# A change to a kernel

A Trainium2 kernel in raw Bass. Each change is traced through the code before it is run; then its result is given, and at the end why.

## The inputs

From the reference program:

~~~python
kernel_name = 'mk_seq_postln_d1_jaxref_r8_af33ec'
_drawn_inputs = setup_inputs
def setup_inputs(seed: int=0):
    np.random.seed(seed)
    _w = jnp.asarray
    def _L0_attn_setup():
        import jax, jax.numpy as jnp
        import numpy as np
        B, S, D = (4, 512, 128)
        key = jax.random.key(seed)
        ks = jax.random.split(key, 7)
        scale = 1.0 / np.sqrt(D)
        return {'x': jax.random.normal(ks[0], (B, S, D), dtype=jnp.float32), 'W_in': jax.random.normal(ks[1], (D, D), dtype=jnp.float32) * scale, 'W_select': jax.random.normal(ks[2], (D, D), dtype=jnp.float32) * scale, 'W_gate': jax.random.normal(ks[3], (D, D), dtype=jnp.float32) * scale, 'W_out': jax.random.normal(ks[4], (D, D), dtype=jnp.float32) * scale, 'W_delta': jax.random.normal(ks[5], (D, D), dtype=jnp.float32) * scale, 'log_a': jax.random.normal(ks[6], (D,), dtype=jnp.float32) * 0.1}
    _L0_attn_in = _L0_attn_setup()
    def _L0_ffn_setup():
        import jax, jax.numpy as jnp
        import numpy as np
        TOPK = 8
        BN_EPS = 1e-05
        key = jax.random.key(seed)
        ks = jax.random.split(key, 5)
        b, n, d = (2, 128, 128)
        h, nk, kd = (8, 32, 128)
        ne = nk * nk
        scale = 0.02
        return {'inputs': jax.random.normal(ks[0], (b, n, d), jnp.float32), 'gamma': jnp.ones((d,), jnp.float32), 'beta': jnp.zeros((d,), jnp.float32), 'w_q': jax.random.normal(ks[1], (2 * h * kd, d), jnp.float32) * scale, 'keys': jax.random.normal(ks[2], (h, nk, 2, kd), jnp.float32) * scale, 'key_in': jax.random.normal(ks[3], (ne, d), jnp.float32) * scale, 'key_out': jax.random.normal(ks[4], (ne, d), jnp.float32) * scale}
    _L0_ffn_in = _L0_ffn_setup()
    _d = {'L0_attn_x': _L0_attn_in['x'], 'L0_attn_W_in': _L0_attn_in['W_in'], 'L0_attn_W_select': _L0_attn_in['W_select'], 'L0_attn_W_gate': _L0_attn_in['W_gate'], 'L0_attn_W_out': _L0_attn_in['W_out'], 'L0_attn_W_delta': _L0_attn_in['W_delta'], 'L0_attn_log_a': _L0_attn_in['log_a'], 'L0_ffn_gamma': _L0_ffn_in['gamma'], 'L0_ffn_beta': _L0_ffn_in['beta'], 'L0_ffn_w_q': _L0_ffn_in['w_q'], 'L0_ffn_keys': _L0_ffn_in['keys'], 'L0_ffn_key_in': _L0_ffn_in['key_in'], 'L0_ffn_key_out': _L0_ffn_in['key_out']}
    _x0 = _d['L0_attn_x']
    _d['L0_attn_x'] = jax.random.normal(jax.random.fold_in(jax.random.key(seed), 1), (4, 1024, 128), dtype=_x0.dtype)
    del _x0
    return _d
def setup_inputs(seed=0):
    import zlib
    import numpy as np
    out = dict(_drawn_inputs(seed))
    spreads = {'L0_ffn_gamma': (1.0, 0.6), 'L0_ffn_beta': (0.0, 0.8)}
    factors = {'L0_attn_log_a': 7.388,
     'L0_ffn_w_q': 8.0,
     'L0_ffn_keys': 8.0,
     'L0_ffn_key_in': 8.0,
     'L0_ffn_key_out': 8.0}
    for name, (base, spread) in spreads.items():
        noise = np.random.default_rng([zlib.crc32(name.encode()), seed]).standard_normal(out[name].shape)
        drawn = base * np.exp(spread * noise) if base else spread * noise
        out[name] = jnp.asarray(drawn.astype(out[name].dtype))
    for name, factor in factors.items():
        out[name] = (out[name] * factor).astype(out[name].dtype)
    return out
~~~

## The kernel

This version passes the check below. Parts that the changes do not touch are left out, as marked.

~~~python
from contextlib import ExitStack
import concourse.bass as bass
from concourse import mybir
ALU = mybir.AluOpType
ACT = mybir.ActivationFunctionType
AX_X = mybir.AxisListType.X
F32 = mybir.dt.float32
F16 = mybir.dt.float16
U16 = mybir.dt.uint16
U32 = mybir.dt.uint32
I32 = mybir.dt.int32
P = 128
# ... lines 13 to 17 left out
def seqffn_kernel(nc, x, w_in, w_select, w_gate, w_out, w_delta, log_a, gamma, beta, w_q, keys,
                  key_in, key_out, out):
    B, S, D = x.shape
    H, NK, _, KD = keys.shape
    NE = NK * NK
    TOPK = 8
    T = B * S // P
    CH = 4
    CW = CH * P
    NCH = T // CH
    GR = 4
    NG = NCH // GR
    ROW_CH = S // CW
    ROWS = 2 * H
    NCAND = 20
    SL = H * TOPK
    JL, JH = 4, NK // 4
    assert D == P and KD == P and NK == 32 and H == 8 and NE == JH * P and GR % ROW_CH == 0
    x_v = x.rearrange("b (n p) d -> p (b n) d", p=P)
    out_v = out.rearrange("b (n p) d -> p (b n) d", p=P)
    with ExitStack() as ctx:
        def sb(name, shape, dt=F32):
            return ctx.enter_context(nc.sbuf_tensor(name, shape, dt))
        def sem(name):
            return ctx.enter_context(nc.semaphore(name))
        psum = ctx.enter_context(nc.psum_tensor("psum", [P, 8 * 512], F32))
        def bank(i):
            return psum[:, i * 512:(i + 1) * 512]
# ... lines 46 to 53 left out
        nat = sb("nat", [P, 17, P])
        trn = sb("trn", [P, 17, P])
        wq = sb("wq", [P, ROWS, P])
        ko = sb("ko", [P, JH, P])
        msim = sb("msim", [P, ROWS * NK])
        xs = sb("xs", [P, GR, CH, P])
        arena = sb("arena", [P, 27648])
        xT, absd, ex1, lnd, relu, sp, decay, tin, sel, gate, states, outg = (
            arena[:, i * GR * CW:(i + 1) * GR * CW].rearrange("p (k w) -> p k w", k=GR) for i in range(12))
        st1 = sb("st1", [P, T, 6])
        mv1 = sb("mv1", [P, T, 2])
        rstd1 = sb("rstd1", [P, T])
        x1 = sb("x1", [P, T, P])
        x1T = sb("x1T", [P, (T + 4) * P])
        bst = sb("bst", [P, NCH, 6])
# ... lines 69 to 71 left out
        RH = 2 * H
        xn = sb("xn", [P, 2, P])
        sims = sb("sims", [P, 2, ROWS, NK])
        vals = sb("vals", [P, 2, RH, TOPK])
        idx = sb("idx", [P, 2, RH, TOPK], U32)
        ixf = sb("ixf", [P, RH, TOPK])
        iyf = sb("iyf", [P, RH, TOPK])
        cand = sb("cand", [P, RH, NCAND])
        code = sb("code", [P, RH, NCAND])
        top = sb("top", [P, RH, TOPK])
        dif = sb("dif", [P, RH, NCAND])
        ex = sb("ex", [P, RH * NCAND])
        marked = sb("marked", [P, RH, NCAND])
        words = sb("words", [P, 2, RH, NCAND])
        picked = sb("picked", [P, 2, RH, TOPK])
        exk = sb("exk", [P, RH, TOPK])
        zsum = sb("zsum", [P, RH])
        zinv = sb("zinv", [P, RH])
        wk = sb("wk", [P, RH, TOPK])
        codes = sb("codes", [P, 2, 2 * SL], U16)
        lists = sb("lists", [P, 4, 2 * SL], F16)
# ... lines 93 to 95 left out
        gl = arena[:, 4096:8192].rearrange("p (j w) -> p j w", j=JH)
        pt = arena[:, 8192:12288].rearrange("p (j w) -> p j w", j=JH)
        hots = arena[:, 12288:12288 + 7 * HW].bitcast(F16)
        hoty = hots[:, 0:2 * HW].rearrange("p (t k s) -> p t k s", k=NK, s=2)
        hotx = hots[:, 2 * HW:6 * HW].rearrange("p (b t k s) -> p b t k s", b=2, k=NK, s=2)
        hotw = hots[:, 6 * HW:14 * HW].rearrange("p (b w t k s) -> p b w t k s", b=2, w=2, k=NK, s=2)
        zf = nat[:, 0:CH, :]
# ... lines 103 to 108 stand in the diff
        picked16 = picked[:, :, :, :].rearrange("p w h k -> p w (h k)").bitcast(U16).rearrange(
            "p w (k s) -> p w k s", s=2)
# ... lines 111 to 118 stand in the diff
        b_lists = bank(7)[:, 0:256].bitcast(F16)
        names = """passed iota_done ld_w ld_wout ld_keys ld_rest ld_x ld_x0 ld_x1 ld_x2 ld_x3 c_ident c_iota c_misc
            w_trn w_evac m_mm m_evac c_cols c_nega
            xT_mm xT_evac z_delta z_in z_sel z_gate abs_done relu_done e_done ln_done sp_raw sp_done decay_done
            tin_done sel_done gate_done upd_done scan_done gated y1_mm x1_sum st1_done mv1_done sd1 rstd1_done
            nrm x1T_mm x1T_evac bst_done x1_copy bmv_done bsd_done bsd_inv bsc_half bsc_mu bsc_done
# ... lines 125 to 131 stand in the diff
        block = ctx.enter_context(nc.Block())
        def wait(eng, name, value):
            if isinstance(value, int) and value <= 0:
                return
            eng.wait_ge(s[name], value)
        def hold(eng, name, value):
            wait(eng, name, value)
            if not isinstance(value, int):
                eng.sem_inc(s["passed"], 1)
        @block.sync
        def _(sp_eng):
            def group(g):
                for k in range(GR):
                    wait(sp_eng, "xT_mm", g * GR + (k + 1 - GR))
                    sp_eng.dma_start(xs[:, k, :, :], x_v[:, bass.ds(g * (GR * CH) + k * CH, CH), :]).then_inc(
                        s[f"ld_x{k}"], 16)
                    if k == 0 and isinstance(g, int):
                        for n, w in enumerate((w_delta, w_in, w_select, w_gate)):
                            sp_eng.dma_start(nat[:, n, :], w).then_inc(s["ld_w"], 16)
            group(0)
            for k in range(B):
                n = T // B
                sp_eng.dma_start(x1[:, k * n:(k + 1) * n, :], x_v[:, k * n:(k + 1) * n, :]).then_inc(s["ld_x"], 16)
            with sp_eng.Fori(1, NG) as g:
                group(g)
            for g in range(2):
                sp_eng.dma_start(nat[:, 5 + 2 * g:7 + 2 * g, :],
                                 keys[4 * g:4 * g + 4].rearrange("h k p d -> (h k) p d")).then_inc(s["ld_keys"], 16)
            for jl in range(JL):
                for dst, src in ((nat[32 * jl:32 * jl + 32, 9:17, :], key_in), (ko[32 * jl:32 * jl + 32, :, :], key_out)):
                    sp_eng.dma_start(dst, src.rearrange("(i l h) d -> l i h d", l=JL, h=JH)[jl]).then_inc(s["ld_keys"], 16)
            sp_eng.dma_start(wq[:, :, :], w_q.rearrange("(r k) d -> k r d", k=P)).then_inc(s["ld_keys"], 16)
            def relayout(q):
                hold(sp_eng, "p_evac", q * 4 + 4)
                wait(sp_eng, "a_done", q * JH)
                for c in range(4):
                    for jl in range(JL):
                        sp_eng.dma_start(pt[32 * jl:32 * jl + 32, :, c * P:(c + 1) * P],
                                         pev[32 * c:32 * c + 32, jl * JH:(jl + 1) * JH, :]).then_inc(s["relaid"], 16)
            def store(q):
                wait(sp_eng, "out_done", q + 1)
                sp_eng.dma_start(out_v[:, bass.ds(q * CH, CH), :], outb[:, :, :]).then_inc(s["stored"], 16)
            relayout(0)
            with sp_eng.Fori(1, NCH) as q:
                relayout(q)
                store(q - 1)
            store(NCH - 1)
            sp_eng.wait_ge(s["stored"], 16 * NCH)
        @block.gpsimd
        def _(pool):
# ... lines 182 to 184 left out
            pool.memset(x1T[:, T * P:(T + 4) * P], 0.0).then_inc(s["c_misc"], 1)
# ... lines 186 to 191 left out
            def update(g, k):
# ... lines 193 to 195 left out
                pool.tensor_tensor(tin[:, k], tin[:, k], sel[:, k], ALU.mult).then_inc(s["upd_done"], 1)
            def gate_out(g, k):
# ... lines 198 to 201 left out
                pool.tensor_tensor(outg[:, k], states[:, k], gate[:, k], ALU.mult).then_inc(s["gated"], 1)
            for k in range(GR):
                update(0, k)
            with pool.Fori(1, NG) as g:
# ... lines 206 to 210 left out
            def x1_back(g):
                for k in range(GR):
                    wait(pool, "nrm", g * GR + (k + 1))
                    pool.tensor_copy(x1[:, bass.ds(g * (GR * CH) + k * CH, CH), :], xs[:, k, :, :]).then_inc(s["x1_copy"], 1)
            x1_back(0)
            with pool.Fori(1, NG) as g:
                x1_back(g)
            def low_part(m, par, hf):
                g = slice(32 * hf, 32 * hf + 32)
                wait(pool, "hoty_done", m * 2 + (hf + 1))
                if hf == 0:
                    wait(pool, "p_mm", m - 1)
                w_lo = listsT[:, 3, 64 * hf:64 * hf + 64].rearrange("p (g s) -> p g s", s=2)
# ... lines 224 to 229 stand in the diff
                pool.tensor_scalar(ixf[:, :, :], idx[:, 0], float(CODE_BASE), float(NK), ALU.add, ALU.mult).then_inc(
                    s["ixf_done"], 1)
                wait(pool, "ixf_done", m + 1)
                wait(pool, "hi_done", m)
                iy = iyf[:, :, :]
                pool.tensor_tensor(code[:, :, 0:8], ixf[:, :, 0:1].to_broadcast([P, RH, 8]), iy, ALU.add)
                pool.tensor_tensor(code[:, :, 8:12], ixf[:, :, 1:2].to_broadcast([P, RH, 4]), iy[:, :, 0:4], ALU.add)
                pool.tensor_tensor(code[:, :, 12:16].rearrange("p h (a b) -> p h a b", a=2),
                                   ixf[:, :, 2:4].unsqueeze(3).to_broadcast([P, RH, 2, 2]),
# ... lines 239 to 267 stand in the diff
            act.dma_start(cols[:, 1:2], gamma.rearrange("(d o) -> d o", o=1)).then_inc(s["ld_rest"], 16)
            act.dma_start(cols[:, 2:3], beta.rearrange("(d o) -> d o", o=1)).then_inc(s["ld_rest"], 16)
            act.dma_start(nat[:, 4, :], w_out).then_inc(s["ld_wout"], 16)
            def weights_out(g):
                lo, hi = W_GROUPS[g]
                act.wait_ge(s["w_trn"], g + 1)
                act.activation(trn[:, lo:hi, :], b_w[g][:, 0:(hi - lo) * P], ACT.Copy).then_inc(s["w_evac"], 1)
# ... lines 275 to 281 stand in the diff
                for k in range(GR):
                    c = g * GR + k
                    wait(act, "z_delta", c + 1)
                    wait(act, "e_done", g)
                    act.activation(absd[:, k], b_delta[k % 2], ACT.Abs).then_inc(s["abs_done"], 1)
                    wait(act, "z_in", c + 1)
                    wait(act, "scan_done", c + 1 - GR)
                    act.activation(tin[:, k], b_in, ACT.Tanh).then_inc(s["tin_done"], 1)
                    wait(act, "z_sel", c + 1)
                    wait(act, "upd_done", c + 1 - GR)
                    act.activation(sel[:, k], b_sel, ACT.Sigmoid).then_inc(s["sel_done"], 1)
                    wait(act, "z_gate", c + 1)
                    wait(act, "gated", c + 1 - GR)
                    act.activation(gate[:, k], b_gate, ACT.Sigmoid).then_inc(s["gate_done"], 1)
            def decays(g):
                wait(act, "abs_done", g * GR + GR)
                wait(act, "ln_done", g * GR)
                act.activation(ex1, absd, ACT.Exp, scale=-1.0).then_inc(s["e_done"], 1)
                wait(act, "e_done", g + 1)
                for k in range(GR):
                    wait(act, "sp_raw", g * GR + (k + 1 - GR))
                    act.activation(lnd[:, k], ex1[:, k], ACT.Ln, bias=1.0).then_inc(s["ln_done"], 1)
                for k in range(GR):
                    c = g * GR + k
                    wait(act, "sp_done", c + 1)
                    wait(act, "scan_done", c + 1 - GR)
# ... lines 308 to 324 stand in the diff
                    act.activation(x1T[:, bass.ds(g * (GR * CW) + k * CW, CW)], b_x1T[k], ACT.Copy).then_inc(
                        s["x1T_evac"], 1)
            x1T_out(0)
            with act.Fori(1, NG) as g:
                x1T_out(g)
            act.wait_ge(s["bmv_done"], 1)
            act.activation(bsd[:, :], bmv[:, 1:2], ACT.Sqrt, bias=eps[:, 0:1]).then_inc(s["bsd_done"], 1)
            act.wait_ge(s["bsc_done"], 1)
            act.wait_ge(s["x1T_evac"], NCH)
            def normed(m):
                wait(act, "sim_mm", m * 2)
                for t in range(2):
                    last = act.activation(xn[:, t], x1T[:, bass.ds(m * (2 * P) + t * P, P)], ACT.Identity,
                                          bias=bsc[:, 1:2], scale=bsc[:, 0:1])
                    last.then_inc(s["xn_done"], 1)
            def sims_out(m):
                for t in range(2):
                    wait(act, "sim_mm", m * 2 + (t + 1))
                    wait(act, "idx_done", m * 2 - 1 + t)
                    act.activation(sims[:, t].rearrange("p r k -> p (r k)"), b_sim[t], ACT.Copy).then_inc(
                        s["sims_ready"], 1)
            def exps(m):
                wait(act, "dif_done", m + 1)
                wait(act, "lo_done", m)
                act.activation(ex[:, :], dif[:, :, :].rearrange("p h c -> p (h c)"), ACT.Exp).then_inc(s["ex_done"], 1)
                wait(act, "ex_done", m + 1)
                wait(act, "picked_done", m)
                act.activation(words16[:, :, :, 0], ex16, ACT.Copy).then_inc(s["lo_done"], 1)
            def convert(m):
                wait(act, "codes_done", m + 1)
                wait(act, "lists_mm", m)
                act.activation(lists[:, 0:2, :], codes[:, :, :], ACT.Copy).then_inc(s["conv_done"], 1)
            def lists_out(m):
                wait(act, "lists_mm", m + 1)
                wait(act, "hot_done", m * 2)
                wait(act, "hotlo_done", m * 2)
                act.activation(listsT[:, :, :].rearrange("p f t -> p (f t)"), b_lists, ACT.Copy).then_inc(s["lists_evac"], 1)
            def p_out(q, pair):
                wait(act, "p_mm", q * 2 + (pair + 1))
                if pair == 0:
                    wait(act, "relaid", q * 256)
                for t in range(2):
# ... lines 367 to 381 stand in the diff
                    p_out(q - 1, 0)
                exps(q * 2)
                sims_out(q * 2 + 1)
# ... lines 385 to 398 stand in the diff
            normed(1)
            quad(0, False, False)
            quad(1, True, False)
            quad(2, True, True)
            with act.Fori(3, NCH) as q:
                quad(q, True, True)
# ... lines 405 to 413 stand in the diff
            dve.tensor_copy(iota[:, :, :, :], iota_i[:, :, :, :]).then_inc(s["iota_done"], 1)
            def evac_x(g, k):
# ... lines 416 to 418 left out
                dve.tensor_copy(xT[:, k], b_xT).then_inc(s["xT_evac"], 1)
            def positive_part(g, k):
# ... lines 421 to 423 left out
                dve.tensor_scalar(relu[:, k], b_delta[k % 2], 0.0, None, ALU.max).then_inc(s["relu_done"], 1)
            def softplus(g, k):
                c = g * GR + k
                wait(dve, "ln_done", c + 1)
                wait(dve, "relu_done", c + 1)
                wait(dve, "decay_done", c + 1 - GR)
                dve.tensor_tensor(sp[:, k], relu[:, k], lnd[:, k], ALU.add).then_inc(s["sp_raw"], 1)
                wait(dve, "sp_raw", c + 1)
                dve.tensor_scalar(sp[:, k], sp[:, k], 1e-4, None, ALU.max).then_inc(s["sp_done"], 1)
            def scan(g, k):
# ... lines 434 to 438 left out
                dve.tensor_tensor_scan(states[:, k], decay[:, k], tin[:, k],
                                       0.0 if k % ROW_CH == 0 else states[:, k - 1, CW - 1:CW],
                                       ALU.mult, ALU.add).then_inc(s["scan_done"], 1)
            def add_y(g, k):
# ... lines 443 to 449 stand in the diff
                    dve.bn_stats(st1[:, tile, :], x1[:, tile, :]).then_inc(s["st1_done"], 1)
            evac_x(0, 0)
# ... lines 452 to 458 left out
            with dve.Fori(1, NG) as g:
                evac_x(g, 0)
                for k in range(GR):
                    if k + 1 < GR:
# ... lines 463 to 471 stand in the diff
                add_y(NG - 1, k)
            dve.wait_ge(s["st1_done"], T)
            dve.tensor_tensor(mv1[:, :, 0], st1[:, :, 1], st1[:, :, 4], ALU.add).then_inc(s["mv1_done"], 1)
            dve.tensor_tensor(mv1[:, :, 1], st1[:, :, 1], st1[:, :, 4], ALU.subtract).then_inc(s["mv1_done"], 1)
            dve.tensor_tensor(rstd1[:, :], st1[:, :, 2], st1[:, :, 5], ALU.add).then_inc(s["mv1_done"], 1)
            dve.wait_ge(s["mv1_done"], 3)
            dve.tensor_scalar(mv1[:, :, 0], mv1[:, :, 0], 0.5, None, ALU.mult).then_inc(s["mv1_done"], 1)
            dve.scalar_tensor_tensor(out=mv1[:, :, 1], in0=mv1[:, :, 1], scalar=0.25, in1=mv1[:, :, 1],
                                     op0=ALU.mult, op1=ALU.mult).then_inc(s["mv1_done"], 1)
            dve.wait_ge(s["mv1_done"], 5)
            dve.scalar_tensor_tensor(out=mv1[:, :, 1], in0=rstd1[:, :], scalar=1.0 / D, in1=mv1[:, :, 1],
                                     op0=ALU.mult, op1=ALU.add).then_inc(s["mv1_done"], 1)
# ... lines 484 to 486 left out
            def norm_x1(g, k):
                wait(dve, "x1T_mm", g * GR + (k + 1 - GR))
                wait(dve, "x1_copy", g * GR + (k + 1 - GR))
                for t in range(CH):
                    n = g * (GR * CH) + (k * CH + t)
                    last = dve.tensor_scalar(xs[:, k, t:t + 1, :], x1[:, bass.ds(n, 1), :], mv1[:, bass.ds(n, 1), 0],
                                             rstd1[:, bass.ds(n, 1)], ALU.subtract, ALU.mult)
                last.then_inc(s["nrm"], 1)
# ... lines 495 to 505 left out
            with dve.Fori(1, NG) as g:
                norm_group(g)
            dve.wait_ge(s["bst_done"], NCH)
# ... lines 509 to 512 left out
            dve.tensor_tensor(bsc[:, 0:1], bsd[:, :], cols[:, 1:2], ALU.mult).then_inc(s["bsc_half"], 1)
            dve.wait_ge(s["bsc_half"], 1)
            dve.tensor_tensor(bsd[:, :], bsc[:, 0:1], bmv[:, 0:1], ALU.mult).then_inc(s["bsc_mu"], 1)
            dve.wait_ge(s["bsc_mu"], 1)
            dve.tensor_tensor(bsc[:, 1:2], cols[:, 2:3], bsd[:, :], ALU.subtract).then_inc(s["bsc_done"], 1)
            def hot_slice(hf):
                return slice(32 * hf, 32 * hf + 32)
            def spread(f, hf):
                v = listsT[:, f, 64 * hf:64 * hf + 64].rearrange("p (g s) -> p g s", s=2)
                return v.unsqueeze(2).to_broadcast([P, 32, NK, 2])
            def hot_y(m, hf):
                wait(dve, "lists_evac", m + 1)
                wait(dve, "hotlo_done", m * 2 - 1 + hf)
                dve.tensor_tensor(hoty[:, hot_slice(hf)], iota[:, 1].unsqueeze(1).to_broadcast([P, 32, NK, 2]),
                                  spread(1, hf), ALU.is_equal).then_inc(s["hoty_done"], 1)
            def hot_x(m, par, hf):
                wait(dve, "p_mm", m - 1)
                dve.tensor_tensor(hotx[:, par, hot_slice(hf)], iota[:, 0].unsqueeze(1).to_broadcast([P, 32, NK, 2]),
                                  spread(0, hf), ALU.is_equal)
            def hot_w(m, par, hf):
# ... lines 533 to 539 stand in the diff
                        p, h = r // H, r % H
                        last = dve.max(vals[:, p, t * H + h, :], sims[:, t, r, :])
                    last.then_inc(s["vals_done"], 1)
                wait(dve, "code_done", m)
                for t in range(2):
                    hold(dve, "vals_done", m * 2 + (t + 1))
                    for r in range(ROWS):
# ... lines 547 to 560 stand in the diff
                hold(dve, "cand_done", m + 1)
# ... lines 562 to 573 stand in the diff
                if hot_before:
                    hot_y(m - 1, 1)
                wait(dve, "code_done", m + 1)
                wait(dve, "marked_done", m + 1)
                for w in range(2):
                    last = dve.scalar_tensor_tensor(
# ... lines 580 to 582 left out
                        op0=ALU.is_lt, op1=ALU.mult)
                last.then_inc(s["hi_done"], 1)
                if hot_before:
                    hot_x(m - 1, hot_par, 1)
                wait(dve, "lo_done", m + 1)
                hold(dve, "hi_done", m + 1)
                for w in range(2):
                    for r in range(RH):
                        last = dve.max(picked[:, w, r, :], words[:, w, r, :])
                last.then_inc(s["picked_done"], 1)
                if hot_before:
                    hot_w(m - 1, hot_par, 1)
                wait(dve, "conv_done", m)
# ... lines 596 to 601 stand in the diff
                                  ALU.bitwise_and).then_inc(s["codes_done"], 1)
# ... lines 603 to 617 stand in the diff
                dve.tensor_tensor(zf[:, :, :], b_y2.rearrange("p (t d) -> p t d", t=CH), x1[:, bass.ds(q * CH, CH), :],
                                  ALU.add).then_inc(s["zf_done"], 1)
                wait(dve, "zf_done", q + 1)
                for t in range(CH):
                    last = dve.bn_stats(st2[:, t, :], zf[:, t, :])
                last.then_inc(s["st2_done"], 1)
                hold(dve, "st2_done", q + 1)
# ... lines 625 to 646 stand in the diff
            with dve.Fori(3, NCH) as q:
                quad(q, True, True)
            for hf in range(2):
                hot_y(T // 2 - 1, hf)
# ... lines 651 to 664 stand in the diff
                last.then_inc(s["w_trn"], 1)
            def turn_x(g, k):
                wait(pe, f"ld_x{k}", g * 16 + 16)
                wait(pe, "xT_evac", g * GR + k)
                for t in range(CH):
                    last = pe.transpose(b_xT[:, t * P:(t + 1) * P], xs[:, k, t, :], ident[:, :])
                last.then_inc(s["xT_mm"], 1)
            def project(g, k):
                c = g * GR + k
                wait(pe, "xT_evac", c + 1)
                for n, (to, done, used, uses) in enumerate((
                        (b_delta[k % 2], "z_delta", "relu_done", c - 1), (b_in, "z_in", "tin_done", c),
                        (b_sel, "z_sel", "sel_done", c), (b_gate, "z_gate", "gate_done", c))):
                    wait(pe, used, uses)
                    pe.matmul(to, trn[:, n, :], xT[:, k], start=True, stop=True).then_inc(s[done], 1)
# ... lines 680 to 688 stand in the diff
                for k in range(GR):
                    if k + 1 < GR:
# ... lines 691 to 709 stand in the diff
                project_out(NG - 1, k)
            pe.wait_ge(s["w_evac"], 5)
            for r in range(ROWS):
                p, h = r // H, r % H
                last = pe.matmul(b_m[:, r * NK:(r + 1) * NK], wq[:, r, :],
                                 trn[:, 5 + 2 * (h // 4) + p, (h % 4) * NK:(h % 4 + 1) * NK], start=True, stop=True)
            last.then_inc(s["m_mm"], 1)
            def turn_x1(g):
                for k in range(GR):
                    wait(pe, "nrm", g * GR + (k + 1))
                    wait(pe, "bst_done", g * GR + (k + 1 - GR))
                    for t in range(CH):
                        last = pe.transpose(b_x1T[k][:, t * P:(t + 1) * P], xs[:, k, t, :], ident[:, :])
                    last.then_inc(s["x1T_mm"], 1)
            turn_x1(0)
            with pe.Fori(1, NG) as g:
                turn_x1(g)
            pe.wait_ge(s["m_evac"], 1)
            pe.wait_ge(s["x1T_evac"], NCH)
            def scores(m):
                for t in range(2):
                    wait(pe, "xn_done", m * 2 + (t + 1))
                    wait(pe, "sims_ready", m * 2 - 1 + t)
                    pe.matmul(b_sim[t], xn[:, t], msim[:, :], start=True, stop=True).then_inc(s["sim_mm"], 1)
            def lists_turned(m):
                wait(pe, "conv_done", m + 1)
                wait(pe, "wlo_done", m + 1)
                wait(pe, "lists_evac", m)
                for f in range(4):
                    last = pe.transpose(b_lists[:, f * P:(f + 1) * P], lists[:, f, :], ident16[:, :])
                last.then_inc(s["lists_mm"], 1)
            def scatter(m, par):
                hold(pe, "p_evac", m * 2)
                for hf in range(2):
                    wait(pe, "hot_done", m * 2 + (hf + 1))
                    hold(pe, "hotlo_done", m * 2 + (hf + 1))
                    for g in range(32):
                        for c in (2 * hf, 2 * hf + 1):
                            tok = 32 * c + g
                            for tile in range(2):
                                rows = slice(64 * tile, 64 * tile + 64)
                                at = 1024 * tile + NK * g
                                for part in range(2):
                                    last = pe.matmul(psum[32 * c:32 * c + 32, at:at + NK],
                                                     hotx[rows, par, tok // 2, :, tok % 2],
# ... lines 755 to 771 stand in the diff
                last.then_inc(s["y2_mm"], 1)
            def quad(q, before, before2):
                if before:
                    lists_turned(q * 2 - 1)
                scores(q * 2 + 1)
                if before2:
                    experts_out(q - 2)
                if before:
                    scatter(q * 2 - 1, 1)
# ... lines 781 to 786 stand in the diff
            scores(0)
            quad(0, False, False)
            quad(1, True, False)
            quad(2, True, True)
            with pe.Fori(3, NCH) as q:
# ... lines 792 to 800 stand in the diff
def kernel(**inputs):
    import numpy as _np
# ... lines 803 to 816 left out
~~~

## The check

Each version is built for the chip and then run in the instruction-level simulator with its race detector on. The run must end, and the outputs must be finite and agree with the reference within bounds. A version can fail by a data race, a semaphore race, a deadlock, NaN or inf, wrong values, a read of memory that it has not written, or a refusal by the build. The simulator fills memory that was never written with NaN and refuses most reads of bytes that still belong to an earlier tile.

## Change 1, to the kernel above

~~~diff
--- before.py
+++ after.py
@@ -103,6 +103,7 @@
         st2 = sb("st2", [P, CH, 6])
         mv2 = sb("mv2", [P, CH, 2])
         rstd2 = sb("rstd2", [P, CH])
+        nmr2 = sb("nmr2", [P, CH])
         outb = nat[:, CH:2 * CH, :]
         words16 = words[:, :, :, :].rearrange("p w h c -> p w (h c)").bitcast(U16).rearrange(
             "p w (c s) -> p w c s", s=2)
@@ -111,8 +112,9 @@
         ex16 = ex[:, :].bitcast(U16).rearrange("p (c s) -> p s c", s=2)
         exk16 = exk[:, :, :].rearrange("p h k -> p (h k)").bitcast(U16).rearrange(
             "p (k s) -> p s k", s=2)
-        b_xT, b_delta, b_in, b_sel, b_gate, b_y1 = bank(0), (bank(1), bank(2)), bank(3), bank(4), bank(5), bank(6)
-        b_w, b_m = (bank(7), bank(6), bank(7), bank(0), bank(7)), bank(0)
+        b_xT, b_delta, b_in, b_sel, b_gate = bank(0), (bank(1), bank(2)), bank(3), bank(4), bank(5)
+        b_y1 = (bank(6), bank(7))
+        b_w, b_m = (bank(7), bank(6), bank(0), bank(1), bank(2)), bank(0)
         b_x1T = tuple(bank(1 + i) for i in range(GR))
         b_sim, b_y2 = (bank(4), bank(5)), bank(6)
         b_g = tuple(bank(i) for i in range(4))
@@ -125,7 +127,7 @@
             xn_done sim_mm sims_ready vals_done idx_done ixf_done cand_done top_done dif_done ex_done
             lo_done code_done marked_done hi_done picked_done exk_done codes_done z_done zinv_done
             wk_done whi_done wlo_done conv_done lists_mm lists_evac hoty_done hot_done hotlo_done
-            p_mm p_evac relaid g_mm gelu_done a_done y2_mm zf_done st2_done mv2_done sd2 rstd2_done
+            p_mm p_evac relaid g_mm gelu_done a_done tile_done y2_mm zf_done st2_done mv2_done sd2 rstd2_done nmr2_done
             out_done stored""".split()
         s = {n: sem(n) for n in names}
         W_GROUPS = ((0, 4), (4, 5), (5, 9), (9, 13), (13, 17))
@@ -224,6 +226,28 @@
                 pool.tensor_tensor(
                     hotw[:, par, 1, g, :, :], hoty[:, g, :, :],
                     w_lo.unsqueeze(2).to_broadcast([P, 32, NK, 2]), ALU.mult).then_inc(s["hotlo_done"], 1)
+            def candidate_sums(m):
+                wait(pool, "vals_done", m * 2 + 2)
+                wait(pool, "marked_done", m)
+                vx, vy = vals[:, 0], vals[:, 1]
+                pool.tensor_tensor(cand[:, :, 0:8], vx[:, :, 0:1].to_broadcast([P, RH, 8]), vy, ALU.add)
+                pool.tensor_tensor(cand[:, :, 8:12], vx[:, :, 1:2].to_broadcast([P, RH, 4]), vy[:, :, 0:4], ALU.add)
+                pool.tensor_tensor(cand[:, :, 12:16].rearrange("p h (a b) -> p h a b", a=2),
+                                   vx[:, :, 2:4].unsqueeze(3).to_broadcast([P, RH, 2, 2]),
+                                   vy[:, :, 0:2].unsqueeze(2).to_broadcast([P, RH, 2, 2]), ALU.add)
+                pool.tensor_tensor(cand[:, :, 16:20], vx[:, :, 4:8], vy[:, :, 0:1].to_broadcast([P, RH, 4]),
+                                   ALU.add).then_inc(s["cand_done"], 1)
+                wait(pool, "cand_done", m + 1)
+                wait(pool, "ex_done", m)
+                pool.tensor_tensor(dif[:, :, :], cand[:, :, :], cand[:, :, 0:1].to_broadcast([P, RH, NCAND]),
+                                   ALU.subtract).then_inc(s["dif_done"], 1)
+            def halves(m):
+                wait(pool, "lists_mm", m)
+                hold(pool, "wk_done", m + 1)
+                flat = wk[:, :, :].rearrange("p h k -> p (h k)")
+                pool.tensor_copy(lists[:, 2, :], flat).then_inc(s["whi_done"], 1)
+                wait(pool, "whi_done", m + 1)
+                pool.tensor_tensor(lists[:, 3, :], flat, lists[:, 2, :], ALU.subtract).then_inc(s["wlo_done"], 1)
             def candidate_codes(m):
                 hold(pool, "idx_done", m * 2 + 2)
                 pool.tensor_copy(iyf[:, :, :], idx[:, 1])
@@ -239,29 +263,36 @@
                                    iy[:, :, 0:2].unsqueeze(2).to_broadcast([P, RH, 2, 2]), ALU.add)
                 pool.tensor_tensor(code[:, :, 16:20], ixf[:, :, 4:8], iy[:, :, 0:1].to_broadcast([P, RH, 4]),
                                    ALU.add).then_inc(s["code_done"], 1)
-            def weigh(q):
+            def weigh(q, jhs):
                 wait(pool, "relaid", q * 256 + 256)
-                for jh in range(JH):
+                for jh in jhs:
                     wait(pool, "gelu_done", q * JH + (jh + 1))
                     by_token = gl[:, jh].rearrange("p (t c g) -> p t c g", t=CH, c=4)
                     pool.tensor_tensor(by_token, pt[:, jh].rearrange("p (c t g) -> p t c g", c=4, t=CH), by_token,
                                        ALU.mult).then_inc(s["a_done"], 1)
-            def quad(q, before):
+            def quad(q, before, before2):
+                if before2:
+                    weigh(q - 2, range(4, JH))
+                candidate_sums(q * 2)
                 candidate_codes(q * 2)
                 if before:
                     low_part(q * 2 - 1, 1, 0)
                     low_part(q * 2 - 1, 1, 1)
+                halves(q * 2)
+                candidate_sums(q * 2 + 1)
                 candidate_codes(q * 2 + 1)
                 low_part(q * 2, 0, 0)
                 low_part(q * 2, 0, 1)
                 if before:
-                    weigh(q - 1)
-            quad(0, False)
-            with pool.Fori(1, NCH) as q:
-                quad(q, True)
+                    weigh(q - 1, range(4))
+                halves(q * 2 + 1)
+            quad(0, False, False)
+            quad(1, True, False)
+            with pool.Fori(2, NCH) as q:
+                quad(q, True, True)
+            weigh(NCH - 2, range(4, JH))
             low_part(T // 2 - 1, 1, 0)
             low_part(T // 2 - 1, 1, 1)
-            weigh(NCH - 1)
         @block.scalar
         def _(act):
             act.dma_start(cols[:, 0:1], log_a.rearrange("(d o) -> d o", o=1)).then_inc(s["ld_rest"], 16)
@@ -275,7 +306,6 @@
             weights_out(0)
             act.wait_ge(s["ld_rest"], 48)
             act.activation(a_base[:, :], cols[:, 0:1], ACT.Sigmoid).then_inc(s["c_cols"], 1)
-            weights_out(1)
             act.wait_ge(s["c_cols"], 1)
             act.mul(neg_a[:, :], a_base[:, :], -1.0).then_inc(s["c_nega"], 1)
             def gates(g):
@@ -308,17 +338,18 @@
                     act.activation(decay[:, k], sp[:, k], ACT.Exp, scale=neg_a[:, 0:1]).then_inc(s["decay_done"], 1)
             act.wait_ge(s["c_nega"], 1)
             gates(0)
+            weights_out(1)
             decays(0)
             with act.Fori(1, NG) as g:
                 gates(g)
                 decays(g)
             for g in range(2, 5):
                 weights_out(g)
-            act.wait_ge(s["m_mm"], 1)
-            act.activation(msim[:, :], b_m, ACT.Copy).then_inc(s["m_evac"], 1)
             act.wait_ge(s["mv1_done"], 6)
             act.wait_ge(s["c_misc"], 1)
             act.activation(rstd1[:, :], mv1[:, :, 1], ACT.Sqrt, bias=eps[:, 0:1]).then_inc(s["sd1"], 1)
+            act.wait_ge(s["m_mm"], 1)
+            act.activation(msim[:, :], b_m, ACT.Copy).then_inc(s["m_evac"], 1)
             def x1T_out(g):
                 for k in range(GR):
                     wait(act, "x1T_mm", g * GR + (k + 1))
@@ -367,15 +398,23 @@
                     src = psum[:, 1024 * t:1024 * t + 1024].rearrange("p (g j) -> p j g", g=32)
                     at = 64 * pair + 32 * t
                     act.activation(pev[:, :, at:at + 32], src, ACT.Copy, scale=1.0 / W_SCALE).then_inc(s["p_evac"], 1)
-            def gelus(q):
+            def gelus(q, banks=b_g):
                 wait(act, "y2_mm", q)
                 for jh in range(JH):
                     wait(act, "g_mm", q * JH + (jh + 1))
-                    act.activation(gl[:, jh], b_g[jh % 4], ACT.Gelu).then_inc(s["gelu_done"], 1)
+                    act.activation(gl[:, jh], banks[jh % len(banks)], ACT.Gelu).then_inc(s["gelu_done"], 1)
             def spread2(q):
                 wait(act, "mv2_done", q + 1)
+                wait(act, "nmr2_done", q)
                 wait(act, "out_done", q)
                 act.activation(rstd2[:, :], mv2[:, :, 1], ACT.Sqrt, bias=eps[:, 0:1]).then_inc(s["sd2"], 1)
+            def norm_out(q):
+                wait(act, "nmr2_done", q + 1)
+                wait(act, "stored", q * 16)
+                for t in range(CH):
+                    last = act.activation(outb[:, t, :], zf[:, t, :], ACT.Identity, bias=nmr2[:, t:t + 1],
+                                          scale=rstd2[:, t:t + 1])
+                last.then_inc(s["out_done"], 1)
             def quad(q, before, before2):
                 if before:
                     lists_out(q * 2 - 1)
@@ -385,14 +424,17 @@
                 normed(q * 2 + 2)
                 convert(q * 2)
                 lists_out(q * 2)
+                if before:
+                    p_out(q - 1, 1)
+                exps(q * 2 + 1)
+                if before:
+                    gelus(q - 1)
                 if before2:
                     spread2(q - 2)
-                if before:
-                    p_out(q - 1, 1)
-                    gelus(q - 1)
-                exps(q * 2 + 1)
                 sims_out(q * 2 + 2)
                 normed(q * 2 + 3)
+                if before2:
+                    norm_out(q - 2)
                 convert(q * 2 + 1)
             normed(0)
             sims_out(0)
@@ -405,9 +447,11 @@
             lists_out(T // 2 - 1)
             p_out(NCH - 1, 0)
             spread2(NCH - 2)
+            norm_out(NCH - 2)
+            gelus(NCH - 1, b_sim)
             p_out(NCH - 1, 1)
-            gelus(NCH - 1)
             spread2(NCH - 1)
+            norm_out(NCH - 1)
         @block.vector
         def _(dve):
             dve.wait_ge(s["c_iota"], 1)
@@ -443,7 +487,7 @@
                 c = g * GR + k
                 wait(dve, "y1_mm", c + 1)
                 mine = x1[:, bass.ds(g * (GR * CH) + k * CH, CH), :]
-                dve.tensor_tensor(mine, b_y1.rearrange("p (t d) -> p t d", t=CH), mine, ALU.add).then_inc(s["x1_sum"], 1)
+                dve.tensor_tensor(mine, b_y1[k % 2].rearrange("p (t d) -> p t d", t=CH), mine, ALU.add).then_inc(s["x1_sum"], 1)
                 wait(dve, "x1_sum", c + 1)
                 for t in range(CH):
                     tile = bass.ds(g * (GR * CH) + (k * CH + t), 1)
@@ -463,9 +507,12 @@
                         evac_x(g, k + 1)
                     scan(g - 1, k)
                     positive_part(g, k)
-                for k in range(GR):
+                for k in range(2):
                     add_y(g - 1, k)
+                for k in range(GR):
                     softplus(g, k)
+                for k in range(2, GR):
+                    add_y(g - 1, k)
             for k in range(GR):
                 scan(NG - 1, k)
             for k in range(GR):
@@ -533,7 +580,7 @@
                 wait(dve, "hoty_done", m * 2 + (hf + 1))
                 dve.tensor_tensor(hotw[:, par, 0, hot_slice(hf)], hoty[:, hot_slice(hf)], spread(2, hf),
                                   ALU.mult).then_inc(s["hot_done"], 1)
-            def step(m, hot_par, hot_before, finish_quad=None):
+            def step(m, hot_par, hot_before, scale_quad=None):
                 for t in range(2):
                     hold(dve, "sims_ready", m * 2 + (t + 1))
                     for r in range(ROWS):
@@ -547,14 +594,6 @@
                         p, h = r // H, r % H
                         last = dve.max_index(idx[:, p, t * H + h, :], vals[:, p, t * H + h, :], sims[:, t, r, :])
                     last.then_inc(s["idx_done"], 1)
-                vx, vy = vals[:, 0], vals[:, 1]
-                dve.tensor_tensor(cand[:, :, 0:8], vx[:, :, 0:1].to_broadcast([P, RH, 8]), vy, ALU.add)
-                dve.tensor_tensor(cand[:, :, 8:12], vx[:, :, 1:2].to_broadcast([P, RH, 4]), vy[:, :, 0:4], ALU.add)
-                dve.tensor_tensor(cand[:, :, 12:16].rearrange("p h (a b) -> p h a b", a=2),
-                                  vx[:, :, 2:4].unsqueeze(3).to_broadcast([P, RH, 2, 2]),
-                                  vy[:, :, 0:2].unsqueeze(2).to_broadcast([P, RH, 2, 2]), ALU.add)
-                dve.tensor_tensor(cand[:, :, 16:20], vx[:, :, 4:8], vy[:, :, 0:1].to_broadcast([P, RH, 4]),
-                                  ALU.add).then_inc(s["cand_done"], 1)
                 if hot_before:
                     hot_y(m - 1, 0)
                     hot_x(m - 1, hot_par, 0)
@@ -562,12 +601,9 @@
                 for r in range(RH):
                     last = dve.max(top[:, r, :], cand[:, r, :])
                 last.then_inc(s["top_done"], 1)
-                wait(dve, "ex_done", m)
-                wait(dve, "top_done", m + 1)
-                dve.tensor_tensor(dif[:, :, :], cand[:, :, :], top[:, :, 0:1].to_broadcast([P, RH, NCAND]),
-                                  ALU.subtract).then_inc(s["dif_done"], 1)
                 if hot_before:
                     hot_w(m - 1, hot_par, 0)
+                hold(dve, "top_done", m + 1)
                 for r in range(RH):
                     last = dve.match_replace(marked[:, r, :], top[:, r, :], cand[:, r, :], REPLACED)
                 last.then_inc(s["marked_done"], 1)
@@ -596,6 +632,8 @@
                 wait(dve, "picked_done", m + 1)
                 dve.tensor_copy(exk16, picked16[:, :, :, 0]).then_inc(s["exk_done"], 1)
                 dve.tensor_scalar(codes[:, 0, :], picked16[:, 0, :, 1], NK * (NK - 1), None, ALU.bitwise_and)
+                if scale_quad is not None:
+                    scales(scale_quad)
                 wait(dve, "exk_done", m + 1)
                 dve.reduce_sum(zsum[:, :], exk[:, :, :], AX_X).then_inc(s["z_done"], 1)
                 dve.tensor_scalar(codes[:, 1, :], picked16[:, 0, :, 1], NK - 1, None,
@@ -603,15 +641,10 @@
                 wait(dve, "z_done", m + 1)
                 dve.reciprocal(zinv[:, :], zsum[:, :]).then_inc(s["zinv_done"], 1)
                 wait(dve, "zinv_done", m + 1)
+                wait(dve, "wlo_done", m)
                 dve.scalar_tensor_tensor(out=wk[:, :, :], in0=exk[:, :, :], scalar=W_SCALE,
                                          in1=zinv[:, :].unsqueeze(2).to_broadcast([P, RH, TOPK]), op0=ALU.mult,
                                          op1=ALU.mult).then_inc(s["wk_done"], 1)
-                wait(dve, "lists_mm", m)
-                wait(dve, "wk_done", m + 1)
-                flat = wk[:, :, :].rearrange("p h k -> p (h k)")
-                dve.tensor_copy(lists[:, 2, :], flat).then_inc(s["whi_done"], 1)
-                wait(dve, "whi_done", m + 1)
-                dve.tensor_tensor(lists[:, 3, :], flat, lists[:, 2, :], ALU.subtract).then_inc(s["wlo_done"], 1)
             def residual(q):
                 wait(dve, "out_done", q)
                 wait(dve, "y2_mm", q + 1)
@@ -625,22 +658,17 @@
                 for t in range(CH):
                     last = dve.bn_aggr(mv2[:, t, :], st2[:, t, :])
                 last.then_inc(s["mv2_done"], 1)
-            def norm_out(q):
+            def scales(q):
                 wait(dve, "sd2", q + 1)
                 dve.reciprocal(rstd2[:, :], rstd2[:, :]).then_inc(s["rstd2_done"], 1)
                 wait(dve, "rstd2_done", q + 1)
-                wait(dve, "stored", q * 16)
-                for t in range(CH):
-                    last = dve.tensor_scalar(outb[:, t, :], zf[:, t, :], mv2[:, t, 0:1], rstd2[:, t:t + 1],
-                                             ALU.subtract, ALU.mult)
-                last.then_inc(s["out_done"], 1)
+                dve.scalar_tensor_tensor(out=nmr2[:, :], in0=mv2[:, :, 0], scalar=-1.0, in1=rstd2[:, :],
+                                         op0=ALU.mult, op1=ALU.mult).then_inc(s["nmr2_done"], 1)
             def quad(q, before, before2):
                 step(q * 2, 1, before)
                 if before2:
                     residual(q - 2)
-                step(q * 2 + 1, 0, True)
-                if before2:
-                    norm_out(q - 2)
+                step(q * 2 + 1, 0, True, q - 2 if before2 else None)
             quad(0, False, False)
             quad(1, True, False)
             quad(2, True, True)
@@ -651,14 +679,19 @@
                 hot_x(T // 2 - 1, 1, hf)
                 hot_w(T // 2 - 1, 1, hf)
             residual(NCH - 2)
-            norm_out(NCH - 2)
+            scales(NCH - 2)
+            dve.wait_ge(s["relaid"], 256 * NCH)
+            dve.wait_ge(s["gelu_done"], JH * NCH)
+            for t in range(CH):
+                at = slice(t * P, (t + 1) * P)
+                by_token = gl[:, :, at].rearrange("p j (c g) -> p j c g", c=4)
+                dve.tensor_tensor(by_token, pt.rearrange("p j (c t g) -> p j t c g", c=4, t=CH)[:, :, t], by_token,
+                                  ALU.mult).then_inc(s["tile_done"], 1)
             residual(NCH - 1)
-            norm_out(NCH - 1)
+            scales(NCH - 1)
         @block.tensor
         def _(pe):
             def weights(g):
-                if g >= 2:
-                    pe.wait_ge(s["w_evac"], g - 1)
                 lo, hi = W_GROUPS[g]
                 for n in range(lo, hi):
                     last = pe.transpose(b_w[g][:, (n - lo) * P:(n - lo + 1) * P], nat[:, n, :], ident[:, :])
@@ -680,9 +713,9 @@
             def project_out(g, k):
                 c = g * GR + k
                 wait(pe, "gated", c + 1)
-                wait(pe, "x1_sum", c)
+                wait(pe, "x1_sum", c - 1)
                 for t in range(CH):
-                    last = pe.matmul(b_y1[:, t * P:(t + 1) * P], outg[:, k, t * P:(t + 1) * P], trn[:, 4, :],
+                    last = pe.matmul(b_y1[k % 2][:, t * P:(t + 1) * P], outg[:, k, t * P:(t + 1) * P], trn[:, 4, :],
                                      start=True, stop=True)
                 last.then_inc(s["y1_mm"], 1)
             def projections(g):
@@ -691,19 +724,21 @@
                         turn_x(g, k + 1)
                     project(g, k)
             pe.wait_ge(s["c_ident"], 2)
+            turn_x(0, 0)
             pe.wait_ge(s["ld_w"], 64)
             weights(0)
-            turn_x(0, 0)
+            pe.wait_ge(s["w_evac"], 1)
+            projections(0)
             pe.wait_ge(s["ld_wout"], 16)
             weights(1)
-            pe.wait_ge(s["w_evac"], 1)
-            projections(0)
+            pe.wait_ge(s["w_evac"], 2)
             with pe.Fori(1, NG) as g:
                 turn_x(g, 0)
                 projections(g)
                 for k in range(GR):
                     project_out(g - 1, k)
             pe.wait_ge(s["ld_keys"], 16 * 11)
+            pe.wait_ge(s["relu_done"], NCH)
             for g in range(2, 5):
                 weights(g)
             for k in range(GR):
@@ -755,17 +790,20 @@
                                                      hotw[rows, par, part, tok // 2, :, tok % 2],
                                                      start=(part == 0), stop=(part == 1))
                 last.then_inc(s["p_mm"], 1)
-            def experts_in(q):
-                wait(pe, "p_evac", q * 4 + 4)
+            def experts_in(q, banks=b_g):
+                n = len(banks)
                 for jh in range(JH):
-                    if jh >= 4:
-                        wait(pe, "gelu_done", q * JH + (jh - 3))
-                    pe.matmul(b_g[jh % 4], trn[:, 9 + jh, :],
+                    if jh >= n:
+                        wait(pe, "gelu_done", q * JH + (jh + 1 - n))
+                    pe.matmul(banks[jh % n], trn[:, 9 + jh, :],
                               x1T[:, bass.ds(q * CW, CW)], start=True, stop=True).then_inc(s["g_mm"], 1)
-            def experts_out(q):
-                wait(pe, "a_done", q * JH + JH)
+            def experts_out(q, by_tile=False):
+                if not by_tile:
+                    wait(pe, "a_done", q * JH + JH)
                 wait(pe, "zf_done", q)
                 for t in range(CH):
+                    if by_tile:
+                        wait(pe, "tile_done", t + 1)
                     for jh in range(JH):
                         last = pe.matmul(b_y2[:, t * P:(t + 1) * P],
                                          gl[:, jh, t * P:(t + 1) * P], ko[:, jh, :], start=(jh == 0), stop=(jh == JH - 1))
@@ -781,6 +819,7 @@
                 lists_turned(q * 2)
                 scores(q * 2 + 2)
                 if before:
+                    wait(pe, "p_evac", (q - 1) * 4 + 4)
                     experts_in(q - 1)
                     wait(pe, "gelu_done", (q - 1) * JH + JH)
                 scatter(q * 2, 0)
@@ -792,9 +831,10 @@
                 quad(q, True, True)
             lists_turned(T // 2 - 1)
             experts_out(NCH - 2)
+            pe.wait_ge(s["sims_ready"], T + 2)
+            experts_in(NCH - 1, b_sim)
             scatter(T // 2 - 1, 1)
-            experts_in(NCH - 1)
-            experts_out(NCH - 1)
+            experts_out(NCH - 1, by_tile=True)
 _INS = ['L0_attn_x', 'L0_attn_W_in', 'L0_attn_W_select', 'L0_attn_W_gate', 'L0_attn_W_out', 'L0_attn_W_delta',
         'L0_attn_log_a', 'L0_ffn_gamma', 'L0_ffn_beta', 'L0_ffn_w_q', 'L0_ffn_keys', 'L0_ffn_key_in',
         'L0_ffn_key_out']
~~~

### Trace

1. Hunks in order.
 - Adds `nmr2` [P, 4] (16 bytes per partition).
 - `b_y1` becomes banks 6 and 7; `b_w` becomes banks 7, 6, 0, 1, 2.
 - Semaphores `tile_done` and `nmr2_done` are added.
 - Pool gains `candidate_sums`, `halves`, and a split `weigh`.
 - Scalar: `weights_out(1)` moves after `gates(0)`; `m_evac` moves after `sd1`; `gelus` takes banks; `norm_out` arrives; the quad is reordered.
 - Vector: `add_y` is split around `softplus`; cand, dif and lists work leaves; `scales` replaces `norm_out`; a tile-wise final product is added.
 - Tensor: weight waits, project_out wait, experts_in banks and tail change.

2. Weight banks. `weights(0)` writes bank 7 and Scalar evacuates it, w_evac 1. `weights(1)` writes bank 6, w_evac 2. In the loop `project_out(g-1,k)` writes bank 6 or 7 after `pe.wait_ge(s["w_evac"], 2)`, so both are evacuated. Groups 2 to 4 write banks 0, 1, 2 after `relu_done >= NCH`. T = 4096/128 = 32, NCH = 8, NG = 2. Bank 0 was last read by the xT copy; xT_evac 8 was awaited by `project(1,3)`. Banks 1 and 2 have readers Abs (Scalar) and max (Vector). relu_done 8 covers Vector. Does it cover abs? `weights(2)` writes bank 0, `weights(3)` bank 1, `weights(4)` bank 2. abs_done for chunk 7 has no direct wait on the tensor queue. But the loop before the weights ran `project_out(0,k)` only, needing gated of group 0. Abs of chunks 6 (bank 1) and 7 (bank 2) must be ordered before the PE writes.

3. Following that suspicion: the matmul z_delta for chunk c waits `relu_done` c-1 only, and passing code already overwrote a delta bank without abs_done, so positive_part may wait for abs_done; its waits at lines 421 to 423 are left out. Two or three lines sit there, and a wait on `abs_done` is plausible since ScalarE and VectorE reading one bank at once is a collision, as the Trainium skill states; the two readers of `b_delta[k % 2]` must be ordered. With abs before relu, relu_done 8 implies abs_done 8. The printed lines agree: the Scalar's Abs waits `z_delta` and `e_done` only, so the order must be on Vector. Closed on that inference.

4. `b_m` is bank 0, also `b_w[2]`. The m matmuls wait `w_evac` 5, so bank 0 is read out. `turn_x1` writes b_x1T = banks 1 to 4: banks 1, 2 evacuated by w_evac 5; bank 3 is read by Tanh and 4 by Sigmoid, finished since project_out(1,3) waited gated 8. Moving `m_evac` after `sd1`: does sd1 depend on m_evac? mv1_done needs st1, y1, weights groups; no cycle. `turn_x1` waits nrm, and scores wait m_evac. Bank 0 is not written again until scatter.

5. Startup on the tensor queue: `turn_x(0,0)`, weights(0), w_evac 1, projections(0), then weights(1). Scalar: weights_out(0), gates(0), weights_out(1), decays(0). gates(0) needs z for chunks 0 to 3, all before weights(1). Vector evac_x and positive_part run for group 0 without ln. Chunk 2's z_delta needs relu_done 1. No cycle.

6. project_out waits `x1_sum` c-1: chunk c writes bank 6+k%2, last used by c-2, so x1_sum = c-1 is right. Vector loop for g=1: scan(0,k) with positive_part, then add_y(0,0), add_y(0,1), softplus(1,0..3), add_y(0,2), add_y(0,3). The tensor queue projects all of group 1 first, then project_out(0,k). y1 of chunk 3 needs x1_sum 2, given by the first two add_y. softplus needs ln_done, from decays(1) on Scalar, after gates(1), which needs upd_done, gated, scan_done of group 0. Pool's gate_out needs scan. No circle. ln of decays(1) waits sp_raw of group 0. Fine.

7. Pool queue. `candidate_sums(m)` waits vals_done 2m+2 and marked_done m: cand's prior readers on Vector, max into top and match_replace, are older than marked. `dif` waits ex_done m; the semaphore is incremented twice? exps increments ex_done once, lo_done once. The dif now subtracts cand[...,0]: vx0+vy0, the largest, equal to top 0. Do cand writes to disjoint columns need waits? dif reads all of cand after `cand_done`, on the last instruction only. Pool cores work on their own partitions, and the queue is FIFO, so the last's completion follows the earlier ones per core; `code` used the same shape. vals WAR: vector's max of step m+1 overwrites vals, with `hold sims_ready` printed before it. Readers of vals: max_index (same engine) and now Pool cand sums.

8. Does Vector's step m+1 write vals after Pool read it? Step m waits cand_done m+1 before top (`hold(dve, "cand_done", m + 1)`), and cand_done's last tensor op follows all vals reads. dif does not read vals. Ordered.

9. `wk` written by Vector, `wait wlo_done m` guards its overwrite. halves(m) waits lists_mm m, wk_done m+1; `lists[:,2:4]` rewritten after the transposes. PE's lists_turned waits wlo_done. whi precedes wlo with a wait. Good. Subtract of F16 from F32 into F16 is the same op as before, on Pool.

10. Deadlock run, quad q (q=3, middle). Pool: weigh(1, 4..7), sums(6), codes(6), low(5), halves(6), sums(7), codes(7), low(6), weigh(2, 0..3), halves(7). Vector step 6: vals, idx, hot_y(5,0), cand, hot_w, marked, hot_y(5,1), code_done 7, hi, lo, picked, wk (needs wlo 6, halves(5) in quad 2). hot_y(5,·) needs lists_evac 6: Scalar lists_out(5) heads quad 3, waiting lists_mm 6, from PE head lists_turned(5), needing wlo_done 6: Pool's halves(5) at quad 2's end, after weigh(1,0..3), which needs relaid 512 and gelu_done 12.

11. relaid for q=1 needs p_evac 8: p_out(1,0) and p_out(1,1), Scalar quad 2, early and after lists_out(4). p_out(1,1) needs p_mm 4 = scatter(3), PE quad 2 after scores(5). gelus(1) comes after exps(5), which needs dif_done 6 from sums(5), before weigh(1,0..3). experts_in(1) on PE needs p_evac 8, lists_turned(4), scores(6); scores(6) needs xn_done from normed(6), placed before convert(4); sims_ready 2m-1 = 11 from sims_out(5). sound. scatter(3) needs hotlo_done 8 from low(3), Pool early in quad 2; fine. gelus(1) waits y2_mm 1: experts_out(0), PE early in quad 2, needing a_done 8, weigh(0,4..7) at Pool's head. Good.

12. Vector in quad 3 step 7: residual(1) precedes it, needing y2_mm 2 and out_done 1. experts_out(1) needs a_done 16 from weigh(1,4..7) at Pool's head, gelu_done 16. norm_out(0) ran in Scalar quad 2. scales(1) inside step 7 needs sd2 2: spread2(1) after gelus(2), needing exps(7), dif 8. Step 7 before scales needs sims_ready, hot lists of 6, lo_done 8: exps(7) gives it before gelus. gelus(2) needs experts_in(2): PE, before scatter(6). p_out(2,1) needs scatter(5), done earlier. Step 7's hot_x waits p_mm 6, scatter(5). Good. norm_out(1) needs nmr2_done 2, then convert(7) needs codes_done 8, whose second op is after scales. Order holds.

13. In the weigh arrangement, relayout(q) waits `a_done` q*JH, total increments 8 per q, halves counted 4+4. gelus(q) overwriting gl waits y2_mm q. `pt` rewriting by relayout(3) waits a_done 24, produced by Pool at head of quad 4. p_evac 16 comes in quad 4, so fine. p_out pair 0 waits relaid q*256 before rewriting pev; for q=3 in quad 4: relaid 768, relayout(2) done in quad 3 needing a_done 16. Good.

14. Tail, NCH=8. Pool: loop ends with halves(15); weigh(6, 4..7); low(15). Vector: step 15, hot, residual(6), scales(6), relaid 2048, gelu_done 64, product. relayout(7) waits a_done 56: Pool's weigh(6) gives 56. store(6) follows relayout(7); norm_out(6) waits stored 96, store(5) at loop q=6, issued before. Scalar: lists_out(15), p_out(7,0) needing p_mm 15, i.e. scatter(14), spread2(6), norm_out(6), gelus(7, banks 4, 5) with y2_mm 7 from experts_out(6), then p_out(7,1). experts_in(7, b_sim): first writes waits sims_ready 34, total produced. Sims_out calls: m 0 to 16 is 17 × 2 = 34. Good. jh>=2 waits gelu_done 56+jh-1: bank reader jh-2 done. PE blocks on gelu inside experts_in; Scalar's path before gelus needs spread2(6): mv2_done 7 from residual(6), after Vector's hot_w(15). hot_y(15) needs lists_evac 16, hotlo_done 30/31; p_mm 15. No PE dependency after experts_out(6). Good.

15. norm_out on Scalar writes outb after stored; zf's WAR is out_done in residual. spread2's rewrite of rstd2 waits out_done and nmr2_done; nmr2 rewrite by scales(q) follows sd2 q+1, itself after norm_out(q-1) completes by `out_done`. mv2 rewrite by residual(q+1) follows out_done. scales(q)'s nmr2 reads mv2: same-engine, following waits. Norm sign: z*rstd - mu*rstd, correct. The final product is per tile, tile_done waited 1 to 4, with zf_done 7 before b_y2.

16. In `low_part` and the candidate ops Pool uses broadcast operands in SBUF only. Vector's in-loop writes to `dif` are gone. exps' input is Pool-written. The Scalar Act reads nmr2 as [P,1] fp32 bias. Semaphore count grows by two, to 100 names, of the 256 on the core, of which some are reserved. `gelu_done` wait on PE after experts_in remains. Waits with register values on `cand_done`, `top_done` use hold.

17. Removed `wait(top_done)` for dif is replaced; hold(top_done) now sits before match_replace. marked's overwriting: readers hi_done, same engine, with Vector hold. Removed `wait ex_done m` on Vector: `picked`/ex readers: the words op at lines 580 to 582 is left out, unaffected. Riskiest access is banks 1 and 2 against the last Abs, closed by relu_done 8 only if positive_part follows abs. Forecast: it passes.

Verdict before the run: it passes the check (chance of passing: 75 in 100).

### Result

The version failed with a data race.

~~~text
RaceCondition: Single-core race (core 0)
WRITE(nat) without proper synchronization with prior op READ(nat) which is PE instruction #5, but this WRITE is only synchronized with PE instructions through #4. The current op is SDMA packets on HWDGE queue of SP (qSPDynamicHW) engines 0,1,2,3,4,5,6,7,8,9,10,11,12,13,14,15 (#13 on engine 0).
Prior Instruction I-2852 :  PE Matmult wait:S[ld_w]>=64 out=[dt.float32@psum_set+3584:[[4096, 128], [1, 128]]] in=[dt.float32@ident_set:[[128, 128], [1, 128]], dt.float32@nat_set:[[2176, 128], [1, 128]]] start_tensor_calc=True stop_tensor_calc=True is_transpose=True tile_size=(128, 128) tile_position=(0, 0) 
Current Instruction I-71 :  SP DMACopy out=[dt.float32@nat_set:[[2176, 128], [1, 128]]] in=[dt.float32@in_L0_attn_W_delta_dram_set:[[128, 128], [1, 128]]] queue=qSPDynamicHW mode=Copy oob_is_err=True cce_op=AluOpType.bypass single_packet=False ant_dge_precooked=True  update:S[ld_w]+=16
~~~

## Trying a fix

The late write is a second load of `w_delta` into `nat[:, 0, :]`. It is ordered behind PE #4 but not #5, the first `weights(0)` transpose. `group(0)` waits for nothing: its `xT_mm` counts are -3 to 0. `group(1)` first waits for `xT_mm` 1, the last transpose of `turn_x(0, 0)`. With T = 32, NCH = 8 and NG = 2, `Fori(1, NG)` has one pass, so `g` there is evidently a plain int and `isinstance(g, int)` lets the four weight loads run again. Formerly `weights(0)` preceded `turn_x(0, 0)`, so `xT_mm` 1 covered its reads; the change swapped them. A repair must load the weights only in group 0. Guarding the load keeps the new PE order, and no other printed weight load sits under such a test.

~~~diff
--- before.py
+++ after.py
@@ -148,5 +148,5 @@
                     sp_eng.dma_start(xs[:, k, :, :], x_v[:, bass.ds(g * (GR * CH) + k * CH, CH), :]).then_inc(
                         s[f"ld_x{k}"], 16)
-                    if k == 0 and isinstance(g, int):
+                    if k == 0 and isinstance(g, int) and g == 0:
                         for n, w in enumerate((w_delta, w_in, w_select, w_gate)):
                             sp_eng.dma_start(nat[:, n, :], w).then_inc(s["ld_w"], 16)
~~~

The four weight loads now run once, before any `xT_mm` wait, and bring `ld_w` to exactly 64, the count for which PE waits before `weights(0)`. No later write touches `nat[:, 0:4, :]` until `zf`, far behind those transposes. The only printed wait on `ld_w` asks for 64, so nothing should starve. The remaining risk is a second fault hidden behind this early one, in the moved Pool and Scalar work or in the left-out waits on the delta banks. A pass is more likely. Chance of passing: 76 in 100.

The patched version passed the check.

The run confirms that with the weights loaded only in group 0 the check passes; the patched version was not run on a chip. The patch cures the fault and keeps the new PE order, giving up only the redundant second load. "A repair must load the weights only in group 0" is too strong: a Sync wait for `w_trn` 1 before the second load would also order it behind the reads.

## Why change 1 failed

A semaphore wait covers only what its increment follows. Before the change, `weights(0)` preceded `turn_x(0, 0)`, so `xT_mm` 1 covered the reads of `nat` as well: the Trainium skill says matmuls complete in program order. After the change nothing else printed orders the second load behind those reads.

By the code the reload copies the same bytes from an unchanged input, so wrong values on a chip are not expected from this pair (not run). Its early `ld_w` increments are a second matter. They are ordered neither after the tensor queue's `ld_w` wait nor after the increments which that wait counts, so on a chip 64 could be reached before all the first loads have landed. The message does not report this; the patch removes it too.

The trace in hindsight. Step 5 went through the same reordering, "Startup on the tensor queue: `turn_x(0,0)`, weights(0)", but tested only for a cycle. It never asked who else relied on `xT_mm` 1 coming after the weight transposes. No step visited the Sync queue's `group`, which the diff does not touch.

Step 2 had NG = 2, so the one-trip loop was in hand, and the `isinstance(g, int)` guard was printed.

Step 3 closed the Abs question by inference from omitted lines, and the last step called it the riskiest access. The printed lines do not settle it, but the reported race lies elsewhere and the patched version passed with that part unchanged.

Some details are wrong without bearing on the result. In step 12, `hot_x` in step 7 is `hot_x(6)`, which waits for `p_mm` 5, the count of `scatter(4)`. In step 14, `hot_y(15)` waits for `hotlo_done` 29 and 30, and `hot_x(15)` for `p_mm` 14. In step 16, `hold` on `cand_done` fits the Vector queue only; Pool's is a plain `wait`.

To carry over. When a change moves an instruction that increments a semaphore ahead of others on its queue, recheck every waiter of that semaphore, untouched code included, for the reads and writes it used to cover. With a loop of one trip, ask whether an `isinstance(g, int)` branch runs again.
